# Moving the low part of the operand split, the residual bias add and the layer-norm scale, shift and store from the vector engine to GpSimd, with new semaphores and a separate statistics step

A Trainium2 kernel in raw Bass, reviewed for correctness before it was run.

## The reference

~~~python
import numpy as np
import jax
import jax.numpy as jnp
def _softmax(x, axis=-1):
    return jax.nn.softmax(x, axis=axis)
def _gelu(x):
    return jax.nn.gelu(x, approximate=True)
def _silu(x):
    return jax.nn.silu(x)
def _sigmoid(x):
    return jax.nn.sigmoid(x)
def _layernorm(x, axis=-1, eps=1e-05):
    m = jnp.mean(x, axis=axis, keepdims=True)
    v = jnp.var(x, axis=axis, keepdims=True)
    return (x - m) / jnp.sqrt(v + eps)
def _scatter_add(tgt, idx, src, axis=0):
    return tgt.at[idx].add(src)
def _segment_sum(src, seg, n):
    return jax.ops.segment_sum(src, seg, n)
kernel_name = 'mk_xattn_seq_d1_seqx_r4_8c71c4'
def setup_inputs(seed: int=0):
    np.random.seed(seed)
    _w = jnp.asarray
    def _rec_inputs():
        import jax
        import jax.numpy as jnp
        _rk = jax.random.key(seed)
        x = -0.0002928 + 1 * jax.random.normal(jax.random.fold_in(_rk, 1), (4, 512, 256), jnp.float32)
        _lenS = 512 - jax.random.randint(jax.random.fold_in(_rk, 7), (4,), 0, max(1, 512 // 4) + 1, jnp.int32)
        _lenS2 = 1024 - jax.random.randint(jax.random.fold_in(_rk, 8), (4,), 0, max(1, 1024 // 4) + 1, jnp.int32)
        _ctx_1024P = jax.random.normal(jax.random.fold_in(_rk, 11), (4, 16, 256), jnp.float32)
        _ctx_1024c = jax.random.dirichlet(jax.random.fold_in(_rk, 511), 0.3 * jnp.ones((16,), jnp.float32), (4, 1024))
        _ctx_1024t = jnp.einsum('bsk,bkd->bsd', _ctx_1024c, _ctx_1024P)
        _ctx_1024t = _ctx_1024t * jax.lax.rsqrt(jnp.mean(jnp.square(_ctx_1024t)) + 1e-12) * 0.953939
        ctx_1024 = -1.39393e-06 + 0.999914 * (_ctx_1024t + 0.3 * jax.random.normal(jax.random.fold_in(_rk, 611), (4, 1024, 256), jnp.float32))
        return (x, ctx_1024)
    x, ctx_1024 = _rec_inputs()
    def _L0_xattn_setup():
        import jax, jax.numpy as jnp
        import numpy as np
        B, S, SE, D, H, FF, E, K = (2, 512, 512, 256, 16, 1024, 8, 2)
        HD = D // H
        def _layernorm(x, g, b):
            m = x.mean(-1, keepdims=True)
            v = ((x - m) ** 2).mean(-1, keepdims=True)
            return (x - m) / jnp.sqrt(v + 1e-05) * g + b
        def _attn(q_in, k_in, v_in, wq, bq, wk, bk, wv, bv, wo, bo, causal):
            Bq, Sq, Dm = q_in.shape
            Sk = k_in.shape[1]
            Q = (q_in @ wq + bq).reshape(Bq, Sq, H, HD)
            Kp = (k_in @ wk + bk).reshape(Bq, Sk, H, HD)
            V = (v_in @ wv + bv).reshape(Bq, Sk, H, HD)
            scores = jnp.einsum('bqhd,bkhd->bhqk', Q, Kp) / jnp.sqrt(jnp.float32(HD))
            if causal:
                mask = jnp.tril(jnp.ones((Sq, Sk), bool))
                scores = jnp.where(mask, scores, -jnp.inf)
            a = jax.nn.softmax(scores, axis=-1)
            o = jnp.einsum('bhqk,bkhd->bqhd', a, V).reshape(Bq, Sq, Dm)
            return o @ wo + bo
        def _moe(x, rw, rb, w1, b1, w2, b2):
            T = x.shape[0] * x.shape[1]
            xf = x.reshape(T, D)
            router_weights = jax.nn.softmax(xf @ rw + rb, axis=-1)
            topw, topi = jax.lax.top_k(router_weights, K)
            topw = jax.nn.softmax(topw, axis=-1)
            combine = jnp.zeros((T, E), xf.dtype).at[jnp.arange(T)[:, None], topi].add(topw)
            h = jax.nn.gelu(jnp.einsum('td,edf->etf', xf, w1) + b1[:, None, :], approximate=False)
            eo = jnp.einsum('etf,efd->etd', h, w2) + b2[:, None, :]
            out = jnp.einsum('etd,te->td', eo, combine)
            return out.reshape(x.shape)
        key = jax.random.key(seed)
        ks = jax.random.split(key, 32)
        w = lambda k, shape: jax.random.normal(k, shape, jnp.float32) * 0.02
        inp = {'x': jax.random.normal(ks[0], (B, S, D), jnp.float32), 'encoder_output': jax.random.normal(ks[1], (B, SE, D), jnp.float32), 'sa_wq': w(ks[2], (D, D)), 'sa_bq': jnp.zeros((D,), jnp.float32), 'sa_wk': w(ks[3], (D, D)), 'sa_bk': jnp.zeros((D,), jnp.float32), 'sa_wv': w(ks[4], (D, D)), 'sa_bv': jnp.zeros((D,), jnp.float32), 'sa_wo': w(ks[5], (D, D)), 'sa_bo': jnp.zeros((D,), jnp.float32), 'ca_wq': w(ks[6], (D, D)), 'ca_bq': jnp.zeros((D,), jnp.float32), 'ca_wk': w(ks[7], (D, D)), 'ca_bk': jnp.zeros((D,), jnp.float32), 'ca_wv': w(ks[8], (D, D)), 'ca_bv': jnp.zeros((D,), jnp.float32), 'ca_wo': w(ks[9], (D, D)), 'ca_bo': jnp.zeros((D,), jnp.float32), 'ln1_g': jnp.ones((D,), jnp.float32), 'ln1_b': jnp.zeros((D,), jnp.float32), 'ln2_g': jnp.ones((D,), jnp.float32), 'ln2_b': jnp.zeros((D,), jnp.float32), 'ln3_g': jnp.ones((D,), jnp.float32), 'ln3_b': jnp.zeros((D,), jnp.float32), 'router_w': w(ks[10], (D, E)), 'router_b': jnp.zeros((E,), jnp.float32), 'e_w1': w(ks[11], (E, D, FF)), 'e_b1': jnp.zeros((E, FF), jnp.float32), 'e_w2': w(ks[12], (E, FF, D)), 'e_b2': jnp.zeros((E, D), jnp.float32)}
        return inp
    _L0_xattn_all = _L0_xattn_setup()
    _L0_xattn_in = {k: v for k, v in _L0_xattn_all.items() if k in ('sa_wq', 'sa_bq', 'sa_wk', 'sa_bk', 'sa_wv', 'sa_bv', 'sa_wo', 'sa_bo', 'ca_wq', 'ca_bq', 'ca_wk', 'ca_bk', 'ca_wv', 'ca_bv', 'ca_wo', 'ca_bo', 'ln1_g', 'ln1_b', 'ln2_g', 'ln2_b', 'ln3_g', 'ln3_b', 'router_w', 'router_b', 'e_w1', 'e_b1', 'e_w2', 'e_b2')}
    del _L0_xattn_all
    return {'x': x, 'ctx_1024': ctx_1024, 'L0_xattn_sa_wq': _L0_xattn_in['sa_wq'], 'L0_xattn_sa_bq': _L0_xattn_in['sa_bq'], 'L0_xattn_sa_wk': _L0_xattn_in['sa_wk'], 'L0_xattn_sa_bk': _L0_xattn_in['sa_bk'], 'L0_xattn_sa_wv': _L0_xattn_in['sa_wv'], 'L0_xattn_sa_bv': _L0_xattn_in['sa_bv'], 'L0_xattn_sa_wo': _L0_xattn_in['sa_wo'], 'L0_xattn_sa_bo': _L0_xattn_in['sa_bo'], 'L0_xattn_ca_wq': _L0_xattn_in['ca_wq'], 'L0_xattn_ca_bq': _L0_xattn_in['ca_bq'], 'L0_xattn_ca_wk': _L0_xattn_in['ca_wk'], 'L0_xattn_ca_bk': _L0_xattn_in['ca_bk'], 'L0_xattn_ca_wv': _L0_xattn_in['ca_wv'], 'L0_xattn_ca_bv': _L0_xattn_in['ca_bv'], 'L0_xattn_ca_wo': _L0_xattn_in['ca_wo'], 'L0_xattn_ca_bo': _L0_xattn_in['ca_bo'], 'L0_xattn_ln1_g': _L0_xattn_in['ln1_g'], 'L0_xattn_ln1_b': _L0_xattn_in['ln1_b'], 'L0_xattn_ln2_g': _L0_xattn_in['ln2_g'], 'L0_xattn_ln2_b': _L0_xattn_in['ln2_b'], 'L0_xattn_ln3_g': _L0_xattn_in['ln3_g'], 'L0_xattn_ln3_b': _L0_xattn_in['ln3_b'], 'L0_xattn_router_w': _L0_xattn_in['router_w'], 'L0_xattn_router_b': _L0_xattn_in['router_b'], 'L0_xattn_e_w1': _L0_xattn_in['e_w1'], 'L0_xattn_e_b1': _L0_xattn_in['e_b1'], 'L0_xattn_e_w2': _L0_xattn_in['e_w2'], 'L0_xattn_e_b2': _L0_xattn_in['e_b2']}
def reference(x, ctx_1024, L0_xattn_sa_wq, L0_xattn_sa_bq, L0_xattn_sa_wk, L0_xattn_sa_bk, L0_xattn_sa_wv, L0_xattn_sa_bv, L0_xattn_sa_wo, L0_xattn_sa_bo, L0_xattn_ca_wq, L0_xattn_ca_bq, L0_xattn_ca_wk, L0_xattn_ca_bk, L0_xattn_ca_wv, L0_xattn_ca_bv, L0_xattn_ca_wo, L0_xattn_ca_bo, L0_xattn_ln1_g, L0_xattn_ln1_b, L0_xattn_ln2_g, L0_xattn_ln2_b, L0_xattn_ln3_g, L0_xattn_ln3_b, L0_xattn_router_w, L0_xattn_router_b, L0_xattn_e_w1, L0_xattn_e_b1, L0_xattn_e_w2, L0_xattn_e_b2):
    import jax
    import jax.numpy as jnp
    def _L0_xattn_ref(x, encoder_output, sa_wq, sa_bq, sa_wk, sa_bk, sa_wv, sa_bv, sa_wo, sa_bo, ca_wq, ca_bq, ca_wk, ca_bk, ca_wv, ca_bv, ca_wo, ca_bo, ln1_g, ln1_b, ln2_g, ln2_b, ln3_g, ln3_b, router_w, router_b, e_w1, e_b1, e_w2, e_b2):
        import jax, jax.numpy as jnp
        import numpy as np
        B, S, SE, D, H, FF, E, K = (2, 512, 512, 256, 16, 1024, 8, 2)
        HD = D // H
        def _layernorm(x, g, b):
            m = x.mean(-1, keepdims=True)
            v = ((x - m) ** 2).mean(-1, keepdims=True)
            return (x - m) / jnp.sqrt(v + 1e-05) * g + b
        def _attn(q_in, k_in, v_in, wq, bq, wk, bk, wv, bv, wo, bo, causal):
            Bq, Sq, Dm = q_in.shape
            Sk = k_in.shape[1]
            Q = (q_in @ wq + bq).reshape(Bq, Sq, H, HD)
            Kp = (k_in @ wk + bk).reshape(Bq, Sk, H, HD)
            V = (v_in @ wv + bv).reshape(Bq, Sk, H, HD)
            scores = jnp.einsum('bqhd,bkhd->bhqk', Q, Kp) / jnp.sqrt(jnp.float32(HD))
            if causal:
                mask = jnp.tril(jnp.ones((Sq, Sk), bool))
                scores = jnp.where(mask, scores, -jnp.inf)
            a = jax.nn.softmax(scores, axis=-1)
            o = jnp.einsum('bhqk,bkhd->bqhd', a, V).reshape(Bq, Sq, Dm)
            return o @ wo + bo
        def _moe(x, rw, rb, w1, b1, w2, b2):
            T = x.shape[0] * x.shape[1]
            xf = x.reshape(T, D)
            router_weights = jax.nn.softmax(xf @ rw + rb, axis=-1)
            topw, topi = jax.lax.top_k(router_weights, K)
            topw = jax.nn.softmax(topw, axis=-1)
            combine = jnp.zeros((T, E), xf.dtype).at[jnp.arange(T)[:, None], topi].add(topw)
            h = jax.nn.gelu(jnp.einsum('td,edf->etf', xf, w1) + b1[:, None, :], approximate=False)
            eo = jnp.einsum('etf,efd->etd', h, w2) + b2[:, None, :]
            out = jnp.einsum('etd,te->td', eo, combine)
            return out.reshape(x.shape)
        x = _layernorm(x + _attn(x, x, x, sa_wq, sa_bq, sa_wk, sa_bk, sa_wv, sa_bv, sa_wo, sa_bo, True), ln1_g, ln1_b)
        x = _layernorm(x + _attn(x, encoder_output, encoder_output, ca_wq, ca_bq, ca_wk, ca_bk, ca_wv, ca_bv, ca_wo, ca_bo, False), ln2_g, ln2_b)
        x = _layernorm(x + _moe(x, router_w, router_b, e_w1, e_b1, e_w2, e_b2), ln3_g, ln3_b)
        return x
    x = _L0_xattn_ref(x, ctx_1024, L0_xattn_sa_wq, L0_xattn_sa_bq, L0_xattn_sa_wk, L0_xattn_sa_bk, L0_xattn_sa_wv, L0_xattn_sa_bv, L0_xattn_sa_wo, L0_xattn_sa_bo, L0_xattn_ca_wq, L0_xattn_ca_bq, L0_xattn_ca_wk, L0_xattn_ca_bk, L0_xattn_ca_wv, L0_xattn_ca_bv, L0_xattn_ca_wo, L0_xattn_ca_bo, L0_xattn_ln1_g, L0_xattn_ln1_b, L0_xattn_ln2_g, L0_xattn_ln2_b, L0_xattn_ln3_g, L0_xattn_ln3_b, L0_xattn_router_w, L0_xattn_router_b, L0_xattn_e_w1, L0_xattn_e_b1, L0_xattn_e_w2, L0_xattn_e_b2)
    return x
_drawn_inputs = setup_inputs
def setup_inputs(seed=0):
    import zlib
    import numpy as np
    out = dict(_drawn_inputs(seed))
    spreads = {'L0_xattn_sa_bq': (0.0, 0.8),
     'L0_xattn_sa_bk': (0.0, 0.8),
     'L0_xattn_sa_bv': (0.0, 0.1),
     'L0_xattn_sa_bo': (0.0, 0.1),
     'L0_xattn_ca_bq': (0.0, 0.8),
     'L0_xattn_ca_bk': (0.0, 0.8),
     'L0_xattn_ca_bv': (0.0, 0.1),
     'L0_xattn_ca_bo': (0.0, 0.1),
     'L0_xattn_ln1_g': (1.0, 0.2),
     'L0_xattn_ln1_b': (0.0, 0.1),
     'L0_xattn_ln2_g': (1.0, 0.2),
     'L0_xattn_ln2_b': (0.0, 0.1),
     'L0_xattn_ln3_g': (1.0, 0.2),
     'L0_xattn_ln3_b': (0.0, 0.1),
     'L0_xattn_router_b': (0.0, 0.1),
     'L0_xattn_e_b1': (0.0, 0.34),
     'L0_xattn_e_b2': (0.0, 0.1)}
    factors = {'L0_xattn_sa_wq': 8.0,
     'L0_xattn_sa_wk': 8.0,
     'L0_xattn_sa_wv': 4.033,
     'L0_xattn_ca_wq': 8.0,
     'L0_xattn_ca_wk': 8.0}
    for name, (base, spread) in spreads.items():
        noise = np.random.default_rng([zlib.crc32(name.encode()), seed]).standard_normal(out[name].shape)
        drawn = base * np.exp(spread * noise) if base else spread * noise
        out[name] = jnp.asarray(drawn.astype(out[name].dtype))
    for name, factor in factors.items():
        out[name] = (out[name] * factor).astype(out[name].dtype)
    return out
~~~

## The kernel before

This version passed the check below.

Parts that the change does not touch are left out, as marked.

~~~python
import concourse.bass as bass
from concourse import mybir
from contextlib import ExitStack
F32 = mybir.dt.float32
BF16 = mybir.dt.bfloat16
I32 = mybir.dt.int32
U32 = mybir.dt.uint32
ACT = mybir.ActivationFunctionType
ALU = mybir.AluOpType
X = mybir.AxisListType.X
P = 128
B, S, SE, D = 4, 512, 1024, 256
H, HD = 16, 16
E, FF = 8, 1024
DC, FC = D // P, FF // P
QT, ET = S // P, SE // P
TT = B * QT
TOK = B * S
G = 4
UNITS = H // G
EPS = 1e-5
NEG = -1e30
SCALE = HD ** -0.5
PARTS = 3
Q_PART = [0, 0, 0, 1, 1, 2]
K_PART = [0, 1, 2, 0, 1, 0]
NG = len(Q_PART)
KR = NG * HD
KM = KR + PARTS
SLOT_TILES = TOK * 2 // P + E
RING = 3
SPLITS = 10
CAP = TOK + P
ROW = D + 2
LAST_BATCH = TT - QT
# ... lines 36 to 40 left out
class Count:
# ... lines 42 to 47 left out
    def turns(self, of, amount, k=0):
        n = amount * (self.n // of + k)
        return n if self.register is None else self.register * (self.per // of * amount) + n
    def next(self):
        self.n += 1
        self.taken += 1
# ... lines 54 to 57 left out
    def enter(self, register):
        self.register, self.end = register, self.n + self.per
    def leave(self, runs):
        assert self.n == self.end + self.pad, (self.n, self.end, self.pad)
        self.n += (runs - 1) * (self.per + self.pad)
        self.register, self.end = None, None
def counted(ev):
    k = ev[0]
    if k == "split":
        return ["v", "split", "step", ("stack", ev[1])]
    return {"values": ["a"], "max": ["v"], "max_parts": ["step"] * 4, "max_rows": ["v", "rows"],
            "score": ["a"] + (["tile"] if k == "score" and ev[5] else []) + (["begun"] if k == "score" and ev[3] == 0 and ev[4][0] == 0 else []), "weigh": ["pv"], "o_out": ["unit"], "o_turn": ["v", "step"],
            "att_turn": ["a"] * DC, "norm_turn": ["a"] * DC, "out": ["v"] * (QT // 2) + ["out"] + ["step"] * (2 * QT - 1),
            "norm": ["norm"] + ["step"] * (QT + 2), "route": ["v"], "add_bias": ["step"], "load_x": ["load_x"],
            "load_ctx": ["load_ctx"], "load_res": ["load_res"], "turned": [], "experts_in": [], "constants": [], "rest_in": [], "cross_made": [], "choose": [], "place": ["v"]}[k]
class Counts:
    def __init__(self):
        names = ("v", "a", "split", "rows", "tile", "pv", "begun", "unit", "out", "norm", "step", "load_x", "load_ctx", "load_res") + tuple(
            ("stack", s) for s in range(SPLITS))
        per = {name: 0 for name in names}
        for ev in BODY:
            for name in counted(ev):
                per[name] += 1
# ... lines 81 to 88 left out
        assert self.rows.per % AHEAD_ROWS == 0 and all(c.per % 2 == 0 for c in (self.split, self.tile, self.unit, self.pv))
    def do(self, step, ev, where):
        names = counted(ev)
        want = {name: self.named[name].taken + names.count(name) for name in names}
# ... lines 93 to 100 left out
AHEAD_ROWS = 4
LOOPED = 2
# ... lines 103 to 135 left out
LEAD = 14
AHEAD = 6.0
def max_weight(ev):
    if ev[0] == "max_parts":
        return 2.0
# ... lines 141 to 188 left out
SELF = [(0, u) for u in range(UNITS)]
CROSS = [(1, u) for u in range(UNITS)]
def fixed(b):
    return lambda r: b
SELF_IN = [("split", 0), ("split", 2), ("split", 1), ("split", 3), ("values", 0, 0), ("values", 0, 1)]
def make_steps():
    first_max = with_rows([e for u in range(UNITS) for e in max_steps(0, u)])
    per_batch = [e for k, u in SELF + CROSS[1:] + CROSS[:1] for e in max_steps(k, u)]
    all_max = with_rows(max_steps(1, 0) + per_batch * (B - 1) + [e for u in range(1, UNITS) for e in max_steps(1, u)])
    per = len(per_batch) + len(SELF + CROSS)
    cut = len(max_steps(1, 0)) + 1 + LEAD
    start = [("load_x", fixed(0)), ("load_ctx", fixed(0)), ("load_res", fixed(0))] + SELF_IN + [("constants",), ("load_x", fixed(1))]
    early = len(max_steps(0, 0)) + 5
    start += first_max[:early] + [("rest_in",), ("add_bias",)]
    pieces = {(0, 1): [("split", 4)], (0, 2): [("split", 5)], (1, 0): [("values", 1, 0)], (1, 2): [("values", 1, 1)], (2, 0): [("values", 1, 2)]}
    start += attention_steps(SELF, pieces, first_max[early:], held=0)
    start += [("cross_made",), ("att_turn", 0), ("split", 0), ("out", 0), ("load_res", fixed(1)), ("split", 2), ("norm", 0, fixed(0)), ("norm_turn", 0), ("turned",),
              ("split", 8), ("split", 1), ("split", 3), ("values", 0, 0), ("values", 0, 1)] + all_max[:cut]
    def run(kinds, maxima, before, after_self, nxt, self_next, c_tile, s_tile, loads):
        units = CROSS[:1] + (SELF if kinds else []) + CROSS[1:]
        u1 = 1 + (UNITS if kinds else 0)
        p = {}
        def put(n, kt, *e):
            p.setdefault((n, kt), []).extend(e)
        put(0, 0, ("split", 9))
        put(0, 1, ("values", 1, 3), *loads["x"])
        if before:
            put(0, 1, ("att_turn", 1))
            put(0, 2, ("out", 1, c_tile))
        put(0, 3 if kinds else 1, ("split", 6))
        if before:
            put(0, 4, ("norm", 1, c_tile))
        put(0, 5 if kinds else 2, ("split", 7), *loads["ctx"])
        if before:
            put(0, 6, ("norm_turn", 1))
            put(0, 7, ("turned",), ("route", c_tile))
        if not kinds:
            put(0, 2, ("experts_in",))
            put(1, 1, ("choose",))
            put(1, 3, ("place",))
        if kinds:
            put(2, 0, ("add_bias",))
        if kinds:
            put(u1, 2, ("att_turn", 0))
            put(u1, 3, ("out", 0), *loads["res"])
            put(u1, 5, ("norm", 0, s_tile))
            put(u1, 7, ("norm_turn", 0))
            put(u1 + 1, 0, ("turned",), ("split", 8))
            put(u1 + 1, 1, ("split", 4))
            put(u1 + 1, 2, ("split", 5))
            if self_next:
                put(u1 + 1, 4, ("split", 0))
                put(u1 + 1, 5, ("split", 2))
                put(u1 + 1, 6, ("split", 1))
# ... lines 243 to 250 left out
               lambda r: (B - 1) - r * (B - 1),
               lambda r: r + 1,
               {"x": [("load_x", lambda r: r + 2)], "ctx": [("load_ctx", lambda r: r + 1)], "res": [("load_res", lambda r: r + 2)]})
    assert all_max[cut:cut + per] == all_max[cut + per:cut + 2 * per]
    at = cut + 2 * per
    end = at + per
    rest = run(True, all_max[at:end], True, True, True, False, fixed(1), fixed(3),
               {"x": [], "ctx": [("load_ctx", fixed(3))], "res": []})
    rest += run(False, all_max[end:], True, False, False, False, fixed(2), None, {"x": [], "ctx": [], "res": []})
    rest += [("att_turn", 1), ("out", 1, fixed(3)), ("norm", 1, fixed(3)), ("norm_turn", 1), ("turned",), ("route", fixed(3))]
    return start, body, rest
START, BODY, REST = make_steps()
def decoder_layer(nc, a, out):
    ctx = ExitStack()
    with ctx:
        def sb(name, shape, dt=F32):
            return ctx.enter_context(nc.sbuf_tensor(name, shape, dt))
        def sem(name):
            return ctx.enter_context(nc.semaphore(name))
        parts_dram = nc.dram_tensor("parts_scratch", (SPLITS, PARTS, P, S), BF16).ap()
        max_dram = nc.dram_tensor("max_scratch", (2, PARTS, G * S), BF16).ap()
        slots_dram = nc.dram_tensor("slots_in", (E * CAP, ROW), F32).ap()
        y_dram = nc.dram_tensor("token_out", (3 * TOK + P, D), F32).ap()
# ... lines 274 to 294 left out
        v_bank = [ctx.enter_context(nc.psum_tensor(f"v_bank{i}", [P, 512], F32)) for i in range(RING)]
        a_bank = [ctx.enter_context(nc.psum_tensor(f"a_bank{i}", [P, 512], F32)) for i in range(RING)]
        o_bank = [ctx.enter_context(nc.psum_tensor(f"o_bank{i}", [P, 512], F32)) for i in range(2)]
# ... lines 298 to 311 left out
        part_out = [sem("part_out0"), sem("part_out1")]
        stack_in = [sem(f"stack_in{s}") for s in range(SPLITS)]
        maxp_ready = sem("maxp_ready")
        maxt_out = sem("maxt_out")
        max_in = [sem(f"max_in{i}") for i in range(AHEAD_ROWS)]
        pv_done = sem("pv_done")
        o_out = sem("o_out")
        mean_ready, rstd_ready = sem("mean_ready"), sem("rstd_ready")
        y_ready = sem("y_ready")
        dve_step = sem("dve_step")
        pool_step = sem("pool_step")
        passed = sem("passed")
        att_ctx = ExitStack()
        def sba(name, shape, dt=F32):
            return att_ctx.enter_context(nc.sbuf_tensor(name, shape, dt))
        w = {n: sba("w_" + n, [P, DC, D]) for n in ("sa_wq", "sa_wk", "sa_wv", "sa_wo", "ca_wq", "ca_wk", "ca_wv", "ca_wo")}
        router_w = sba("w_router", [P, DC, E])
        bias = {n: sba("b_" + n, [P, DC]) for n in ("sa_bq", "sa_bk", "sa_bv", "ca_bq", "ca_bk", "ca_bv")}
        out_b = sba("out_b", [P, 2, D])
# ... lines 331 to 356 left out
        FIRST_LOADS = 3 + 6
        N_LOADS = 5 + 1 + 2 + 6 + 1
# ... lines 359 to 372 left out
        def load_weights(sp, e, i):
            sp.dma_start(w1[i][:, :, :], a["e_w1"][bass.ds(e, 1)].rearrange("o (c p) n -> p (o c) n", p=P)).then_inc(w_in[i], 16)
            sp.dma_start(w2[i][:, :, :], a["e_w2"][bass.ds(e, 1)].rearrange("o (c p) n -> p (o c) n", p=P)).then_inc(w_in[i], 16)
        ONE_PAIR = float.fromhex("0x1.007f000000000p+0")
        def ones_rows(stack):
            return stack[KR:KM, :, :].rearrange("p h t -> p (h t)").bitcast(F32)
        class Routing:
# ... lines 380 to 406 left out
            def place(self, step, bank):
# ... lines 408 to 418 left out
                step(vec.reduce_sum(self.slot_f, self.picked, X))
                vec.tensor_copy(x2_all[:, self.t0:self.t0 + n, D + 1], self.idx_f[:, 0, :]).then_inc(slots_ready, 1)
                return vec.tensor_copy(self.slot_i, self.slot_f)
        early = Routing(xres[:, :, :].rearrange("p q d -> p (q d)"), 0, LAST_BATCH)
        CASTS = 8
        @block.sync
        def _(sp):
# ... lines 426 to 430 left out
            for n in ("ca_wk", "ca_wv", "sa_wo", "ca_wq", "ca_wo"):
                sp.dma_start(w[n][:, :, :], a[n].rearrange("(c p) n -> p c n", p=P)).then_inc(const_in, 16)
            sp.dma_start(router_w[:, :, :], a["router_w"].rearrange("(c p) n -> p c n", p=P)).then_inc(const_in, 16)
            for i, n in enumerate(("sa_bo", "ca_bo")):
                sp.dma_start(out_b[:, i, :], a[n].rearrange("(o n) -> o n", o=1).to_broadcast([P, D])).then_inc(const_in, 16)
            for i, n in enumerate(("ln1_g", "ln1_b", "ln2_g", "ln2_b", "ln3_g", "ln3_b")):
                sp.dma_start(ln_gb[:, i, :], a[n].rearrange("(o n) -> o n", o=1).to_broadcast([P, D])).then_inc(const_in, 16)
            sp.dma_start(router_b[:, :], a["router_b"].rearrange("(o n) -> o n", o=1).to_broadcast([P, E])).then_inc(const_in, 16)
            for i in range(2):
                sp.sem_inc(part_out[i], 16)
            sp.sem_inc(maxt_out, 16)
            c = Counts()
            def step(ev, where):
                k, args = ev[0], ev[1:]
                if k == "split":
                    s = args[0]
                    i, stored = c.split.n % 2, c.split.turns(2, 16, 1) + 16
                    c.split.next()
                    sp.wait_ge(split_done, c.split.at())
                    sp.dma_start(parts_dram[s].rearrange("j p t -> p j t"), parts[i][:, :, :]).then_inc(part_out[i], 16)
                    sp.wait_ge(part_out[i], stored)
                    sp.sem_inc(passed, 1)
# ... lines 453 to 468 left out
                    sp.dma_start(max_dram[i].rearrange("j (c t) -> (j c) t", t=P), max_t[:, :]).then_inc(maxt_out, 16)
                    sp.wait_ge(maxt_out, c.rows.at() * 16 + 16)
                    sp.dma_start(q_stack[kind][KR:KM, G * u:G * (u + 1), :].rearrange("p h t -> p (h t)"), max_dram[i]).then_inc(max_in[n], 16)
            walk(sp, c, step)
        @block.gpsimd
        def _(pool):
            c = Counts()
            def step(ev, where):
                k, args = ev[0], ev[1:]
                if k == "out":
                    c.out.next()
                if k == "load_x":
                    if c.v.n:
                        pool.wait_ge(v_full, c.v.at())
                        pool.wait_ge(a_full, c.a.at())
                    pool.dma_start(xt[:, :, :], xt_d[:, :, bass.ds(args[0](where.r) * S, S)]).then_inc(xt_in, 16)
                elif k == "load_ctx":
                    if c.v.n:
                        pool.wait_ge(v_full, c.v.at())
                        pool.wait_ge(a_full, c.a.at())
                    pool.dma_start(ctxt[:, :, :], ctx_d[:, :, bass.ds(args[0](where.r) * SE, SE)]).then_inc(ctx_in, 16)
                elif k == "constants":
                    nc.gpsimd.memset(y[1][:, :, :], 0.0).then_inc(const_made, 1)
                    nc.gpsimd.memset(neg_half[:, :], -0.5).then_inc(const_made, 1)
                    nc.gpsimd.memset(ident[:, :], 0.0).then_inc(const_made, 1)
                    nc.gpsimd.memset(mask_q[:, :], 0.0).then_inc(const_made, 1)
                    nc.gpsimd.memset(mask_k[:, :], 0.0).then_inc(const_made, 1)
                    nc.gpsimd.memset(before_b[:, :], 1.0).then_inc(const_made, 1)
                    nc.gpsimd.memset(ones_b[:, :], 1.0).then_inc(const_made, 1)
                    nc.gpsimd.iota(expert_i[:, :], [[1, E]], base=0, channel_multiplier=0).then_inc(const_made, 1)
                    nc.gpsimd.iota(token_i[:, :], [[P, TT]], base=0, channel_multiplier=1).then_inc(const_made, 1)
                    pool.wait_ge(const_made, 9)
                    nc.gpsimd.affine_select(out=ident[:, :], in_=ident[:, :], compare_op=ALU.not_equal, fill=1.0, base=0,
# ... lines 502 to 507 left out
                                            pattern=[[1, P]], channel_multiplier=-1).then_inc(const_made, 1)
                    pool.wait_ge(const_made, 13)
                    nc.gpsimd.memset(ones_rows(k_stack[1]), ONE_PAIR).then_inc(const_made, 1)
                    pool.wait_ge(const_made, 14)
                    nc.gpsimd.memset(v_ext[1][:, :, :, HD:HD + 1], 1.0).then_inc(const_made, 1)
                    nc.gpsimd.memset(v_ext[1][:, :, :, HD + 1:], 0.0).then_inc(const_made, 1)
                    nc.gpsimd.memset(x2_all[:, TT - QT:TT, 0:D], 0.0).then_inc(const_made, 1)
                elif k == "place":
                    pool.wait_ge(slots_ready, 2)
                    for t in range(LAST_BATCH):
                        for kk in range(2):
                            pool.indirect_dma_start(out=slots_dram, out_offset=bass.IndirectOffsetOnAxis(ap=early.slot_i[:, kk, t:t + 1], axis=0),
                                                    in_=x2_all[:, t, :], in_offset=None).then_inc(scattered, 16)
                    pool.wait_ge(scattered, 16 * 2 * LAST_BATCH)
                elif k == "load_res":
                    pool.dma_start(xres[:, :, :], x_d[:, bass.ds(args[0](where.r) * QT, QT), :]).then_inc(x_in, 16)
                elif k == "out":
                    pool.wait_ge(mean_ready, c.out.at())
                    pool.sem_inc(passed, 1)
                    nc.gpsimd.tensor_scalar(rstd[:, :], mv[:, :, 1], EPS, None, ALU.add).then_inc(pool_step, 1)
                    pool.wait_ge(pool_step, c.out.at())
                    nc.gpsimd.tensor_tensor(rstd[:, :], rstd[:, :], neg_half[:, :], ALU.pow).then_inc(rstd_ready, 1)
            walk(pool, c, step)
        @block.tensor
        def _(pe):
            pe.wait_ge(first_in, 16 * FIRST_LOADS)
# ... lines 534 to 550 left out
            def stacks_ready(kind, u):
                for s in ((u // 2, 2 + u // 2) if kind == 0 else (4 + 2 * (u // 2), 5 + 2 * (u // 2), 8 + u // 2)):
                    pe.wait_ge(stack_in[s], c.stack[s].at() * (16 * NG))
            def step(ev, where):
                k, args = ev[0], ev[1:]
                if k == "split":
                    s = args[0]
                    wname, src, _, ch, t0 = projection(s)
                    if s == 0:
                        pe.wait_ge(xt_in, c.load_x.at() * 16)
                    elif s == 4:
                        pe.wait_ge(ctx_in, c.load_ctx.at() * 16)
# ... lines 563 to 647 left out
                elif k == "norm_turn":
                    pe.wait_ge(y_ready, c.norm.at())
                    transpose_y(args[0])
                    norm_in_o_t = c.a.at(RING)
# ... lines 652 to 657 left out
                elif k == "rest_in":
                    pe.wait_ge(const_in, 16 * N_LOADS)
                    pe.wait_ge(const_cast, CASTS)
                elif k == "cross_made":
                    pe.wait_ge(const_made, 17)
                elif k == "place":
                    bank, n = v_next()
                    pe.wait_ge(route, chosen(1))
                    early.rank(bank).then_inc(v_full, n)
                elif k == "route":
# ... lines 668 to 676 left out
        def _(sc):
# ... lines 678 to 686 left out
            def to_o_t(bname=None):
                for ch in range(DC):
                    bank, n = a_job()
                    kw = {"bias": bias[bname][:, ch:ch + 1]} if bname else {}
                    nc.scalar.activation(o_t[:, ch, :], bank[:, :], ACT.Identity, **kw).then_inc(a_free, n)
            def step(ev, where):
                k, args = ev[0], ev[1:]
                if k == "split":
# ... lines 695 to 700 left out
                    sc.wait_ge(v_full, c.v.at())
                    nc.scalar.activation(parts[i][:, 0, :], bank[:, :], ACT.Identity, bias=bias[bname][:, ch:ch + 1]).then_inc(high_done, 1)
                elif k == "values":
                    kind, pair = args
# ... lines 705 to 707 left out
                elif k == "score":
                    kind, u, kt, js, last_of_tile = args
                    q0 = 0 if kind else kt * P
                    if js[0] == 0:
                        sc.wait_ge(pv_done, c.tile.at(1))
                    bank, n = a_job()
                    nc.scalar.activation(probs[c.tile.n % 2][:, js[0]:js[-1] + 1, q0:S],
# ... lines 715 to 728 left out
        def _(dve):
            dve.wait_ge(first_in, 16 * FIRST_LOADS)
            dve.sem_inc(v_free, RING)
            c = Counts()
            def own(*instructions):
                for ins in instructions:
                    ins.then_inc(dve_step, 1)
# ... lines 736 to 743 left out
            def route_step(*instructions):
                for ins in instructions:
                    ins.then_inc(route, 1)
                    routed[0] += 1
                dve.wait_ge(route, routed[0])
            def step(ev, where):
                k, args = ev[0], ev[1:]
                if k == "split":
                    _, _, bname, ch, _ = projection(args[0])
                    bank = v_bank[c.v.n % RING]
                    n = c.v.next()
                    p, r = parts[c.split.n % 2], rest[c.split.n % 2]
                    c.split.next()
                    dve.wait_ge(high_done, c.split.at())
                    nc.vector.scalar_tensor_tensor(out=r[:, :], in0=bank[:, :], scalar=bias[bname][:, ch:ch + 1], in1=p[:, 0, :],
                                                   op0=ALU.add, op1=ALU.subtract).then_inc(v_free, n)
                    dve.wait_ge(v_free, c.v.at(RING))
                    own(nc.vector.tensor_copy(p[:, 1, :], r[:, :]))
                    nc.vector.tensor_tensor(p[:, 2, :], r[:, :], p[:, 1, :], ALU.subtract).then_inc(split_done, 1)
                elif k == "max":
                    kind, u, js, q, half = args
                    n = S if kind else (q + 1) * P
                    bank, inc = v_job()
                    nc.vector.reduce_max(max_raw[:, js[0]:js[-1] + 1, q, half], bank[:, 0:len(js) * n].rearrange("p (j t) -> p j t", j=len(js)),
                                         X).then_inc(v_free, inc)
                elif k == "max_parts":
                    dve.wait_ge(v_free, c.v.at(RING))
                    raw = max_raw[:, :, :, :].rearrange("p j q h -> p (j q) h")
# ... lines 772 to 777 left out
                    own(nc.vector.tensor_copy(max_p[:, 1, :], max_r[:, :]))
                    nc.vector.tensor_tensor(max_p[:, 2, :], max_r[:, :], max_p[:, 1, :], ALU.subtract).then_inc(maxp_ready, 1)
                elif k == "max_rows":
                    bank, n = v_job()
                    c.rows.next()
                    dve.wait_ge(maxt_out, c.rows.at() * 16)
                    nc.vector.tensor_copy(max_t[:, :], bank[0:PARTS * G * QT, 0:P // 2].bitcast(BF16)).then_inc(v_free, n)
                elif k == "o_turn":
                    kind, u = args
                    dve.wait_ge(v_free, c.v.at(RING))
                    bank, n = v_job()
                    heads = bank[:, :].rearrange("p (q h e) -> p q h e", q=QT, e=2 * HD)
                    own(nc.vector.reciprocal(recip[:, :, :], heads[:, :, :, HD]))
                    nc.vector.tensor_tensor(y[kind][:, :, G * HD * u:G * HD * (u + 1)].rearrange("p q (h d) -> p q h d", d=HD),
                                            heads[:, :, :, 0:HD], recip[:, :, :].unsqueeze(3).to_broadcast([P, QT, G, HD]),
                                            ALU.mult).then_inc(v_free, n)
                elif k == "add_bias":
                    dve.wait_ge(x_in, c.load_res.at() * 16)
                    own(nc.vector.tensor_tensor(xres[:, :, :], xres[:, :, :], out_b[:, 0:1, :].to_broadcast([P, QT, D]), ALU.add))
                elif k == "out":
                    kind = args[0]
                    for pair in range(QT // 2):
                        bank, n = v_job()
                        old = x2_all[:, bass.ds(args[1](where.r) * QT + 2 * pair, 2), 0:D] if kind else xres[:, 2 * pair:2 * pair + 2, :]
                        nc.vector.tensor_tensor(y[kind][:, 2 * pair:2 * pair + 2, :], bank[:, :].rearrange("p (t d) -> p t d", d=D),
                                                old, ALU.add).then_inc(v_free, n)
                    dve.wait_ge(v_free, c.v.at(RING))
                    own(*[nc.vector.bn_stats(stats[:, q, :], y[kind][:, q, :]) for q in range(QT)])
                    dve.sem_inc(passed, 1)
                    c.out.next()
                    for q in range(QT):
                        ins = nc.vector.bn_aggr(mv[:, q, :], stats[:, q, :])
                        if q < QT - 1:
                            ins.then_inc(dve_step, 1)
                            c.step.next()
                        else:
                            ins.then_inc(mean_ready, 1)
                    dve.wait_ge(dve_step, c.step.at())
                    dve.wait_ge(mean_ready, c.out.at())
                elif k == "norm":
                    kind, tile = args[0], args[1](where.r)
                    yk = y[kind]
                    c.norm.next()
                    dve.wait_ge(rstd_ready, c.norm.at())
                    own(*[nc.vector.tensor_scalar(yk[:, q, :], yk[:, q, :], mv[:, q, 0:1], rstd[:, q:q + 1], ALU.subtract, ALU.mult)
                          for q in range(QT)])
                    gam, bet = (ln_gb[:, 2 * kind + i:2 * kind + i + 1, :].to_broadcast([P, QT, D]) for i in range(2))
                    own(nc.vector.tensor_tensor(yk[:, :, :], yk[:, :, :], gam, ALU.mult))
                    nc.vector.tensor_tensor(yk[:, :, :], yk[:, :, :], bet, ALU.add).then_inc(y_ready, 1)
                    dve.wait_ge(y_ready, c.norm.at())
                    dst = x2_all[:, bass.ds(tile * QT, QT), 0:D]
                    if kind:
                        dve.sem_inc(passed, 1)
                        own(nc.vector.tensor_copy(dst, yk[:, :, :]))
                    else:
                        own(nc.vector.tensor_tensor(dst, yk[:, :, :], out_b[:, 1:2, :].to_broadcast([P, QT, D]), ALU.add))
                elif k == "constants":
                    dve.wait_ge(const_made, 10)
                    nc.vector.tensor_copy(ident_b[:, :], ident[:, :]).then_inc(const_cast, 1)
                    nc.vector.memset(ones_rows(k_stack[0]), ONE_PAIR).then_inc(const_cast, 1)
                    nc.vector.memset(v_ext[0][:, :, :, HD:HD + 1], 1.0).then_inc(const_cast, 1)
                    nc.vector.memset(v_ext[0][:, :, :, HD + 1:], 0.0).then_inc(const_cast, 1)
                elif k == "rest_in":
                    dve.wait_ge(const_in, 16 * N_LOADS)
                    nc.vector.tensor_copy(expert_no[:, :], expert_i[:, :]).then_inc(const_cast, 1)
                    nc.vector.tensor_copy(x2_all[:, :, D], token_i[:, :]).then_inc(const_cast, 1)
                    dve.wait_ge(const_cast, 6)
                    nc.vector.tensor_scalar(expert_row[:, :], expert_no[:, :], float(CAP), None, ALU.mult).then_inc(const_cast, 1)
                    nc.vector.tensor_scalar(expert_end[:, :], expert_no[:, :], float(CAP), None, ALU.mult).then_inc(const_cast, 1)
                    dve.wait_ge(const_cast, CASTS)
                elif k == "cross_made":
# ... lines 849 to 859 left out
                elif k == "route":
                    bank, n = v_job()
                    nc.vector.tensor_tensor(logits[:, bass.ds(args[0](where.r) * QT, QT), :], bank[:, 0:QT * E].rearrange("p (q e) -> p q e", e=E),
                                            router_b[:, :].unsqueeze(1).to_broadcast([P, QT, E]), ALU.add).then_inc(v_free, n)
            walk(dve, c, step)
        blocks.close()
# ... lines 866 to 916 left out
        HB = 4
        h_bank = [a_bank[0], a_bank[1], a_bank[2], v_bank[0]]
        t_bank, y_bank = v_bank[1], v_bank[2]
        LAST = E // 2 - 1
# ... lines 921 to 933 left out
        def _(sp):
            sp.dma_start(b1[:, :], a["e_b1"]).then_inc(moe_const, 16)
            sp.dma_start(b2[:, :, :], a["e_b2"].rearrange("(o e) n -> o e n", o=1).to_broadcast([P, E, D])).then_inc(moe_const, 16)
            sp.wait_ge(pads_ready, 1)
            sp.wait_ge(counts_ready, 1)
            for e in range(E):
                end = sp.value_load(end_i[0:1, e:e + 1], min_val=e * CAP, max_val=e * CAP + TOK)
                sp.dma_start(slots_dram[bass.ds(end, P), :], pad_rows[:, :]).then_inc(pads_out, 16)
            sp.wait_ge(pads_out, 16 * E)
            sp.wait_ge(counts_ready, 2)
            def load_tile(g, row):
                sp.dma_start(x_slots[:, bass.ds(g, 1), :].rearrange("p o d -> p (o d)"), slots_dram[bass.ds(row, P), :]).then_inc(x_in_slots, 16)
                sp.wait_ge(x_in_slots, g * 16 + 16)
                sp.sem_inc(passed, 1)
            for e in range(2):
                expert_tiles(sp, e, load_tile, row=True)
            with sp.Fori(0, LAST) as pair:
                for i in range(2):
                    sp.wait_ge(y_full, sp.value_load(first_i[0:1, bass.ds(2 * pair + i + 1, 1)], min_val=0, max_val=SLOT_TILES))
                    sp.sem_inc(passed, 1)
                    load_weights(sp, 2 * pair + i + 2, i)
# ... lines 955 to 968 left out
            for n in range(TT // QT):
                sp.wait_ge(fin_ready, n + 1)
                sp.dma_start(out_view[:, n * QT:(n + 1) * QT, :], x2_all[:, n * QT:(n + 1) * QT, 0:D]).then_inc(out_done, 16)
            sp.wait_ge(out_done, 16 * TT // QT)
        @block.gpsimd
        def _(pool):
            nc.gpsimd.memset(pad_rows[:, :], 0.0).then_inc(moe_made, 1)
            nc.gpsimd.iota(pad_i[:, :], [[0, 1]], base=2 * TOK, channel_multiplier=1).then_inc(moe_made, 1)
            pool.wait_ge(moe_made, 2)
            nc.gpsimd.tensor_copy(pad_rows[:, D:D + 1], pad_i[:, :]).then_inc(pads_ready, 1)
            pool.wait_ge(slots_ready, 4)
            for t in range(TT - QT, TT):
                for k in range(2):
                    pool.indirect_dma_start(out=slots_dram, out_offset=bass.IndirectOffsetOnAxis(ap=late.slot_i[:, k, t - late.t0:t - late.t0 + 1], axis=0),
                                            in_=x2_all[:, t, :], in_offset=None).then_inc(scattered_late, 16)
            pool.wait_ge(scattered_late, 16 * 2 * QT)
            pool.wait_ge(counts_ready, 1)
            pool.sem_inc(counts_ready, 1)
            def tile(g):
                pool.wait_ge(to_ready, g + 1)
                pool.wait_ge(y_evac, g + 2)
# ... lines 990 to 995 left out
        def _(pe):
            pe.wait_ge(route, chosen(2))
            late.rank(v_bank[0]).then_inc(rank_full, 1)
            def transpose_row(g):
# ... lines 1000 to 1004 left out
            transpose_row(0)
            def tile(i, g):
                pe.wait_ge(xcol_ready, g + 1)
                for f in range(FC):
# ... lines 1009 to 1024 left out
        def _(sc):
# ... lines 1026 to 1034 left out
            with sc.Fori(0, E // 2) as pair:
                for i in range(2):
                    e = 2 * pair + i
                    def tile(g):
                        for f in range(FC):
                            sc.wait_ge(h_full, g * FC + f + 1)
                            nc.scalar.activation(hidden[:, f, :], h_bank[f % HB][:, 0:P], ACT.Gelu,
                                                 bias=b1[:, bass.ds(e * FC + f, 1)]).then_inc(gelu_done, 1)
                    expert_tiles(sc, e, tile)
            for n in range(TT // QT):
                sc.wait_ge(var_ready, n + 1)
                nc.scalar.activation(rstd[:, :], rstd[:, :], ACT.Sqrt).then_inc(root_ready, 1)
                sc.wait_ge(move_ready, n + 1)
                for q in range(QT):
                    t = n * QT + q
                    nc.scalar.activation(x2_all[:, t, 0:D], x2_all[:, t, 0:D], ACT.Identity, bias=shift_m[:, q:q + 1],
                                         scale=rstd[:, q:q + 1]).then_inc(normed, 1)
        @block.vector
        def _(dve):
            dve.sem_inc(y_evac, 1)
            nc.vector.memset(ones_f[:, :], 1.0).then_inc(route, 1)
            done = [chosen(1) + placed(1) + 1]
            def step(*instructions):
                for ins in instructions:
                    ins.then_inc(route, 1)
                    done[0] += 1
                dve.wait_ge(route, done[0])
            late.choose(step)
            assert done[0] == chosen(2)
# ... lines 1064 to 1076 left out
            step(nc.vector.tensor_tensor(shifted[:, :, :], logits[:, :, :], top_val[:, :, 0:1].to_broadcast([P, TT, E]), ALU.subtract))
            nc.vector.tensor_tensor(second[:, :], top_val[:, :, 1], top_val[:, :, 0], ALU.subtract).then_inc(shift_ready, 1)
            dve.wait_ge(exp_ready, 2)
            step(nc.vector.reduce_sum(exp_sum[:, :], exps[:, :, :], X))
            step(nc.vector.reciprocal(exp_sum[:, :], exp_sum[:, :]))
            step(nc.vector.tensor_tensor(prob_step[:, :], second[:, :], exp_sum[:, :], ALU.mult))
            nc.vector.tensor_tensor(prob_step[:, :], prob_step[:, :], exp_sum[:, :], ALU.subtract).then_inc(step_ready, 1)
            dve.wait_ge(w_ready, 1)
            step(nc.vector.tensor_scalar(top_w[:, 1, :], prob_step[:, :], 1.0, None, ALU.add))
# ... lines 1086 to 1088 left out
            def copy_column(g):
                dve.wait_ge(t_full, g + 1)
                nc.vector.tensor_copy(x_col[:, :, :], t_bank[:, 0:D].rearrange("p (c t) -> p c t", c=DC)).then_inc(xcol_ready, 1)
            def copy_row(g):
                dve.wait_ge(x_in_slots, g * 16 + 16)
                dve.sem_inc(passed, 1)
                nc.vector.tensor_copy(x_row[:, :], x_slots[:, bass.ds(g, 1), 0:D].rearrange("p o d -> p (o d)")).then_inc(row_ready, 1)
            copy_row(0)
            copy_column(0)
# ... lines 1098 to 1150 left out
_INS = ["x", "xT", "ctxT"] + [f"{k}_{n}" for k in ("sa", "ca") for n in ("wq", "bq", "wk", "bk", "wv", "bv", "wo", "bo")] + [
    "ln1_g", "ln1_b", "ln2_g", "ln2_b", "ln3_g", "ln3_b", "router_w", "router_b", "e_w1", "e_b1", "e_w2", "e_b2"]
def kernel(**inputs):
# ... lines 1154 to 1164 left out
    for name in _INS:
        v = _np.ascontiguousarray(given[name])
        arrays[f"in_{name}"] = v
        aps[name] = nc.dram_tensor(f"in_{name}", v.shape, _mybir.dt.from_np(v.dtype), kind="ExternalInput").ap()
    out = nc.dram_tensor("out", (TOK, D), _mybir.dt.float32, kind="ExternalOutput").ap()
# ... lines 1170 to 1173 left out
~~~

## The change

The change takes elementwise work off the vector engine, which carries the maxima, the splits and the norms of the attention phase. GpSimd now computes the third bf16 part of each split, adds the output bias to the residual, and does the gamma, beta and store steps of the first two layer norms. The old `out` event is divided into `out` and `stats`. Five semaphores are new: `middle_done`, `bias_added`, `centred` and `kept` carry hand-overs between the two engines, and `scaled` orders GpSimd's own steps.

~~~diff
--- before.py
+++ after.py
@@ -63,13 +63,13 @@
         self.register, self.end = None, None
 def counted(ev):
     k = ev[0]
     if k == "split":
-        return ["v", "split", "step", ("stack", ev[1])]
+        return ["v", "split", ("stack", ev[1])]
     return {"values": ["a"], "max": ["v"], "max_parts": ["step"] * 4, "max_rows": ["v", "rows"],
             "score": ["a"] + (["tile"] if k == "score" and ev[5] else []) + (["begun"] if k == "score" and ev[3] == 0 and ev[4][0] == 0 else []), "weigh": ["pv"], "o_out": ["unit"], "o_turn": ["v", "step"],
-            "att_turn": ["a"] * DC, "norm_turn": ["a"] * DC, "out": ["v"] * (QT // 2) + ["out"] + ["step"] * (2 * QT - 1),
-            "norm": ["norm"] + ["step"] * (QT + 2), "route": ["v"], "add_bias": ["step"], "load_x": ["load_x"],
+            "att_turn": ["a"] * DC, "norm_turn": ["a"] * DC, "out": ["v"] * (QT // 2), "stats": ["out"] + ["step"] * (2 * QT - 1),
+            "norm": ["norm"], "route": ["v"], "add_bias": [], "load_x": ["load_x"],
             "load_ctx": ["load_ctx"], "load_res": ["load_res"], "turned": [], "experts_in": [], "constants": [], "rest_in": [], "cross_made": [], "choose": [], "place": ["v"]}[k]
 class Counts:
     def __init__(self):
         names = ("v", "a", "split", "rows", "tile", "pv", "begun", "unit", "out", "norm", "step", "load_x", "load_ctx", "load_res") + tuple(
@@ -201,9 +201,9 @@
     early = len(max_steps(0, 0)) + 5
     start += first_max[:early] + [("rest_in",), ("add_bias",)]
     pieces = {(0, 1): [("split", 4)], (0, 2): [("split", 5)], (1, 0): [("values", 1, 0)], (1, 2): [("values", 1, 1)], (2, 0): [("values", 1, 2)]}
     start += attention_steps(SELF, pieces, first_max[early:], held=0)
-    start += [("cross_made",), ("att_turn", 0), ("split", 0), ("out", 0), ("load_res", fixed(1)), ("split", 2), ("norm", 0, fixed(0)), ("norm_turn", 0), ("turned",),
+    start += [("cross_made",), ("att_turn", 0), ("split", 0), ("out", 0), ("stats", 0), ("load_res", fixed(1)), ("split", 2), ("norm", 0, fixed(0)), ("norm_turn", 0), ("turned",),
               ("split", 8), ("split", 1), ("split", 3), ("values", 0, 0), ("values", 0, 1)] + all_max[:cut]
     def run(kinds, maxima, before, after_self, nxt, self_next, c_tile, s_tile, loads):
         units = CROSS[:1] + (SELF if kinds else []) + CROSS[1:]
         u1 = 1 + (UNITS if kinds else 0)
@@ -213,9 +213,9 @@
         put(0, 0, ("split", 9))
         put(0, 1, ("values", 1, 3), *loads["x"])
         if before:
             put(0, 1, ("att_turn", 1))
-            put(0, 2, ("out", 1, c_tile))
+            put(0, 2, ("out", 1, c_tile), ("stats", 1))
         put(0, 3 if kinds else 1, ("split", 6))
         if before:
             put(0, 4, ("norm", 1, c_tile))
         put(0, 5 if kinds else 2, ("split", 7), *loads["ctx"])
@@ -229,9 +229,9 @@
         if kinds:
             put(2, 0, ("add_bias",))
         if kinds:
             put(u1, 2, ("att_turn", 0))
-            put(u1, 3, ("out", 0), *loads["res"])
+            put(u1, 3, ("out", 0), ("stats", 0), *loads["res"])
             put(u1, 5, ("norm", 0, s_tile))
             put(u1, 7, ("norm_turn", 0))
             put(u1 + 1, 0, ("turned",), ("split", 8))
             put(u1 + 1, 1, ("split", 4))
@@ -256,9 +256,9 @@
     end = at + per
     rest = run(True, all_max[at:end], True, True, True, False, fixed(1), fixed(3),
                {"x": [], "ctx": [("load_ctx", fixed(3))], "res": []})
     rest += run(False, all_max[end:], True, False, False, False, fixed(2), None, {"x": [], "ctx": [], "res": []})
-    rest += [("att_turn", 1), ("out", 1, fixed(3)), ("norm", 1, fixed(3)), ("norm_turn", 1), ("turned",), ("route", fixed(3))]
+    rest += [("att_turn", 1), ("out", 1, fixed(3)), ("stats", 1), ("norm", 1, fixed(3)), ("norm_turn", 1), ("turned",), ("route", fixed(3))]
     return start, body, rest
 START, BODY, REST = make_steps()
 def decoder_layer(nc, a, out):
     ctx = ExitStack()
@@ -317,8 +317,12 @@
         pv_done = sem("pv_done")
         o_out = sem("o_out")
         mean_ready, rstd_ready = sem("mean_ready"), sem("rstd_ready")
         y_ready = sem("y_ready")
+        middle_done = sem("middle_done")
+        bias_added = sem("bias_added")
+        centred, scaled = sem("centred"), sem("scaled")
+        kept = sem("kept")
         dve_step = sem("dve_step")
         pool_step = sem("pool_step")
         passed = sem("passed")
         att_ctx = ExitStack()
@@ -474,9 +478,9 @@
         def _(pool):
             c = Counts()
             def step(ev, where):
                 k, args = ev[0], ev[1:]
-                if k == "out":
+                if k == "stats":
                     c.out.next()
                 if k == "load_x":
                     if c.v.n:
                         pool.wait_ge(v_full, c.v.at())
@@ -513,16 +517,43 @@
                     nc.gpsimd.memset(v_ext[1][:, :, :, HD + 1:], 0.0).then_inc(const_made, 1)
                     nc.gpsimd.memset(x2_all[:, TT - QT:TT, 0:D], 0.0).then_inc(const_made, 1)
                 elif k == "place":
                     pool.wait_ge(slots_ready, 2)
+                    pool.wait_ge(kept, c.norm.at())
                     for t in range(LAST_BATCH):
                         for kk in range(2):
                             pool.indirect_dma_start(out=slots_dram, out_offset=bass.IndirectOffsetOnAxis(ap=early.slot_i[:, kk, t:t + 1], axis=0),
                                                     in_=x2_all[:, t, :], in_offset=None).then_inc(scattered, 16)
                     pool.wait_ge(scattered, 16 * 2 * LAST_BATCH)
+                elif k == "split":
+                    i = c.split.n % 2
+                    c.split.next()
+                    pool.wait_ge(middle_done, c.split.at())
+                    nc.gpsimd.tensor_tensor(parts[i][:, 2, :], rest[i][:, :], parts[i][:, 1, :], ALU.subtract).then_inc(split_done, 1)
+                elif k == "rest_in":
+                    pool.wait_ge(const_in, 16 * N_LOADS)
+                elif k == "add_bias":
+                    pool.wait_ge(x_in, c.load_res.at() * 16)
+                    nc.gpsimd.tensor_tensor(xres[:, :, :], xres[:, :, :], out_b[:, 0:1, :].to_broadcast([P, QT, D]), ALU.add).then_inc(bias_added, 1)
+                elif k == "norm":
+                    kind, tile = args[0], args[1](where.r)
+                    yk = y[kind]
+                    c.norm.next()
+                    gam, bet = (ln_gb[:, 2 * kind + i:2 * kind + i + 1, :].to_broadcast([P, QT, D]) for i in range(2))
+                    pool.wait_ge(centred, c.norm.at() * QT)
+                    nc.gpsimd.tensor_tensor(yk[:, :, :], yk[:, :, :], gam, ALU.mult).then_inc(scaled, 1)
+                    pool.wait_ge(scaled, c.norm.at())
+                    nc.gpsimd.tensor_tensor(yk[:, :, :], yk[:, :, :], bet, ALU.add).then_inc(y_ready, 1)
+                    pool.wait_ge(y_ready, c.norm.at())
+                    pool.sem_inc(passed, 1)
+                    dst = x2_all[:, bass.ds(tile * QT, QT), 0:D]
+                    if kind:
+                        nc.gpsimd.tensor_copy(dst, yk[:, :, :]).then_inc(kept, 1)
+                    else:
+                        nc.gpsimd.tensor_tensor(dst, yk[:, :, :], out_b[:, 1:2, :].to_broadcast([P, QT, D]), ALU.add).then_inc(kept, 1)
                 elif k == "load_res":
                     pool.dma_start(xres[:, :, :], x_d[:, bass.ds(args[0](where.r) * QT, QT), :]).then_inc(x_in, 16)
-                elif k == "out":
+                elif k == "stats":
                     pool.wait_ge(mean_ready, c.out.at())
                     pool.sem_inc(passed, 1)
                     nc.gpsimd.tensor_scalar(rstd[:, :], mv[:, :, 1], EPS, None, ALU.add).then_inc(pool_step, 1)
                     pool.wait_ge(pool_step, c.out.at())
@@ -757,10 +788,9 @@
                     dve.wait_ge(high_done, c.split.at())
                     nc.vector.scalar_tensor_tensor(out=r[:, :], in0=bank[:, :], scalar=bias[bname][:, ch:ch + 1], in1=p[:, 0, :],
                                                    op0=ALU.add, op1=ALU.subtract).then_inc(v_free, n)
                     dve.wait_ge(v_free, c.v.at(RING))
-                    own(nc.vector.tensor_copy(p[:, 1, :], r[:, :]))
-                    nc.vector.tensor_tensor(p[:, 2, :], r[:, :], p[:, 1, :], ALU.subtract).then_inc(split_done, 1)
+                    nc.vector.tensor_copy(p[:, 1, :], r[:, :]).then_inc(middle_done, 1)
                 elif k == "max":
                     kind, u, js, q, half = args
                     n = S if kind else (q + 1) * P
                     bank, inc = v_job()
@@ -783,25 +813,27 @@
                     dve.wait_ge(maxt_out, c.rows.at() * 16)
                     nc.vector.tensor_copy(max_t[:, :], bank[0:PARTS * G * QT, 0:P // 2].bitcast(BF16)).then_inc(v_free, n)
                 elif k == "o_turn":
                     kind, u = args
+                    if u == 0 and c.norm.n:
+                        dve.wait_ge(kept, c.norm.at())
                     dve.wait_ge(v_free, c.v.at(RING))
                     bank, n = v_job()
                     heads = bank[:, :].rearrange("p (q h e) -> p q h e", q=QT, e=2 * HD)
                     own(nc.vector.reciprocal(recip[:, :, :], heads[:, :, :, HD]))
                     nc.vector.tensor_tensor(y[kind][:, :, G * HD * u:G * HD * (u + 1)].rearrange("p q (h d) -> p q h d", d=HD),
                                             heads[:, :, :, 0:HD], recip[:, :, :].unsqueeze(3).to_broadcast([P, QT, G, HD]),
                                             ALU.mult).then_inc(v_free, n)
-                elif k == "add_bias":
-                    dve.wait_ge(x_in, c.load_res.at() * 16)
-                    own(nc.vector.tensor_tensor(xres[:, :, :], xres[:, :, :], out_b[:, 0:1, :].to_broadcast([P, QT, D]), ALU.add))
                 elif k == "out":
                     kind = args[0]
+                    dve.wait_ge(*((kept, c.norm.at()) if kind else (bias_added, c.load_res.at())))
                     for pair in range(QT // 2):
                         bank, n = v_job()
                         old = x2_all[:, bass.ds(args[1](where.r) * QT + 2 * pair, 2), 0:D] if kind else xres[:, 2 * pair:2 * pair + 2, :]
                         nc.vector.tensor_tensor(y[kind][:, 2 * pair:2 * pair + 2, :], bank[:, :].rearrange("p (t d) -> p t d", d=D),
                                                 old, ALU.add).then_inc(v_free, n)
+                elif k == "stats":
+                    kind = args[0]
                     dve.wait_ge(v_free, c.v.at(RING))
                     own(*[nc.vector.bn_stats(stats[:, q, :], y[kind][:, q, :]) for q in range(QT)])
                     dve.sem_inc(passed, 1)
                     c.out.next()
@@ -814,24 +846,14 @@
                             ins.then_inc(mean_ready, 1)
                     dve.wait_ge(dve_step, c.step.at())
                     dve.wait_ge(mean_ready, c.out.at())
                 elif k == "norm":
-                    kind, tile = args[0], args[1](where.r)
-                    yk = y[kind]
+                    kind = args[0]
                     c.norm.next()
                     dve.wait_ge(rstd_ready, c.norm.at())
-                    own(*[nc.vector.tensor_scalar(yk[:, q, :], yk[:, q, :], mv[:, q, 0:1], rstd[:, q:q + 1], ALU.subtract, ALU.mult)
-                          for q in range(QT)])
-                    gam, bet = (ln_gb[:, 2 * kind + i:2 * kind + i + 1, :].to_broadcast([P, QT, D]) for i in range(2))
-                    own(nc.vector.tensor_tensor(yk[:, :, :], yk[:, :, :], gam, ALU.mult))
-                    nc.vector.tensor_tensor(yk[:, :, :], yk[:, :, :], bet, ALU.add).then_inc(y_ready, 1)
-                    dve.wait_ge(y_ready, c.norm.at())
-                    dst = x2_all[:, bass.ds(tile * QT, QT), 0:D]
-                    if kind:
-                        dve.sem_inc(passed, 1)
-                        own(nc.vector.tensor_copy(dst, yk[:, :, :]))
-                    else:
-                        own(nc.vector.tensor_tensor(dst, yk[:, :, :], out_b[:, 1:2, :].to_broadcast([P, QT, D]), ALU.add))
+                    for q in range(QT):
+                        nc.vector.tensor_scalar(y[kind][:, q, :], y[kind][:, q, :], mv[:, q, 0:1], rstd[:, q:q + 1], ALU.subtract,
+                                                ALU.mult).then_inc(centred, 1)
                 elif k == "constants":
                     dve.wait_ge(const_made, 10)
                     nc.vector.tensor_copy(ident_b[:, :], ident[:, :]).then_inc(const_cast, 1)
                     nc.vector.memset(ones_rows(k_stack[0]), ONE_PAIR).then_inc(const_cast, 1)
~~~

## The check

The check is the build for the chip, then a run in the instruction-level simulator with its race detector on. The run must end, and the outputs must be finite and agree with the reference within bounds. The ways it can end:

A. it passes
B. a data race: two accesses to the same memory (SBUF, PSUM or DRAM) that nothing orders, a PSUM bank conflict among them
C. a semaphore race: a wait that different increments can meet, or an increment or clear that is not ordered with a wait and can change what the wait sees
D. deadlock or hang: instructions wait on each other for ever, whether the build finds the cycle, the simulator stops, or the run times out
E. NaN or inf turns up in an output or on the way
F. wrong values: finite, but they differ from the reference by more than the check allows
G. a read of memory that was never written or still holds another tile's data, or an access out of bounds
H. the build refuses the kernel: no space, an operand or instruction that the hardware rules do not allow, or a check of the builder such as low-precision accumulation
I. the chip stops the program with an error

## The review, before the run

**Split buffers.** The vector engine writes `rest[i]` and `parts[i][:, 1, :]`. GpSimd waits on `middle_done`, writes part 2 and raises `split_done`.

The danger is the next vector write of `rest[i]`, two splits later. The vector engine first waits on `high_done`. ScalarE raises that after refilling `parts[i]`, which needs the store counted in `part_out[i]`. SP issues that store after `sp.wait_ge(split_done, c.split.at())`, so GpSimd's read is finished. ScalarE's own wait is not shown, but the initial `sp.sem_inc(part_out[i], 16)` only makes sense with it. The parity `c.split.n % 2` survives the loop because `split.per` is asserted even.

**y[kind].** The order is the vector engine's `tensor_scalar`, then GpSimd multiply, add and store, with the PE transposing after `y_ready`. GpSimd waits for `c.norm.at() * QT`, and four `centred` increments per norm match it. Its dependent steps wait on `scaled` and `y_ready`. This respects the Trainium skill's "GPSIMD Engine Reference", which says that consecutive Pool instructions are no barrier.

The next writer is `o_turn`, which at `u == 0` waits for `kept`. For y[1], `norm` is at (0, 4), before the output of cross unit 0 is turned. For y[0], all self units come later. In START `c.norm.n` is 0 and no wait is needed.

**mv and rstd.** The vector engine no longer waits for its own `tensor_scalar` reads. GpSimd rewrites `rstd` only in a later `stats`, after its `centred` wait. Before the next `bn_aggr`, the vector engine has waited on `kept`, in `out` of kind 1 or in an intervening `o_turn`.

**xres.** At `out` of kind 0 the wait is `bias_added >= c.load_res.at()`. At successive uses the loads number 1, 2, 3, 4 and the adds 1, 2, 3, 4: START has one add, BODY one in each of two trips, REST one. `load_res` follows `stats`, where GpSimd waits on `mean_ready`; that increment follows the `v_free` wait covering the residual reads. The routing scratch over `xres` starts after the fourth `bias_added` wait.

**x2_all.** `out` of kind 1 waits for `kept` over all earlier norms. `place` waits for eight: one in START, four in BODY, three in REST before it. Writes to columns 0:D do not overlap the token and expert-number columns.

**Counts.** `split` loses one step, `norm` loses QT + 2 and `add_bias` loses one, matching the removed `own` calls. `stats` keeps 4 + 3 = 7 = 2*QT - 1. Each new semaphore, and the moved `split_done` and `y_ready`, is shown with one incrementing engine, so no wait has competing increments.

**Deadlock.** All engines walk one event list and every new wait points to the same or an earlier event. GpSimd now does four splits before `constants`. The visible split path needs only `first_in`, `xt_in` and the ring, not `const_made`. A hidden `const_made` wait in an engine prologue would close a cycle, but constants have their own event.

**Operands.** GpSimd touches no PSUM: `rest`, `parts`, `xres`, `y`, `x2_all`, `out_b` and `ln_gb` are SBUF. GpSimd waits `const_in` for all 15 loads in `rest_in`, ahead of `add_bias`. The broadcasts are ordinary three-dimensional patterns. The fp32 minus bf16 subtraction and the norm arithmetic are unchanged.

**Least trusted place.** The ninth `kept`, after the last norm, is waited on by nobody. The expert phase then scatters those rows from `x2_all`. The boundary at `blocks.close()` orders this. The old kernel already leaned on the boundary: the last `route` write to `logits` has no visible wait before `late.choose`. The boundary must therefore wait for completion, and GpSimd should be covered too.

A 84%, B 6%, C 2%, D 3%, E 0.5%, F 1%, G 0.5%, H 2.5%, I 0.5%.

Forecast: A.

## The result

The version passed the check.

## Which parts matter

Each of these was run through the same check:

- the change without its part at lines 517 to 524 (from `for t in range(LAST_BATCH):`) of the kernel before: read memory that it had not written, or went out of bounds ("RuntimeError: Attempt to read data for sbuf tensor mv (id: 22) accessed memory that's uninitialized")
- the change without its part at lines 794 to 833 (from `elif k == "add_bias":`) of the kernel before: was refused by the build ("AssertionError: (6, 4, 0) /   line 759, in decoder_layer: @block.vector /   line 896, in _: walk(dve, c, step)")

## Why

The version passed with the race detector on, so every conflicting pair the run exercised was ordered. The two runs with a part left out bear on one thing. The new event list, `counted` and the branches on GpSimd and on the vector engine must change together.

**The out/stats pairing on GpSimd.** The change moves `c.out.next()` under `if k == "stats":` and, in another part, the branch to `elif k == "stats":`. Without the second part the old `elif k == "out":` branch stays, but the count now advances only at `stats`.

At the first `out`, `pool.wait_ge(mean_ready, c.out.at())` therefore asks for a count that has not moved. That is presumably zero, since `at` is left out. GpSimd then reads `mv[:, :, 1]` before any `bn_aggr`, which fits the reported uninitialised read of `mv`. That run also lacked the only visible increment of `split_done`. The hang this would bring was not seen, because the read failed first.

**The pairing on the vector engine.** Without its part, the vector engine still calls `c.out.next()` in its `out` branch, while `counted` gives that count to `stats`. The build stopped with `(6, 4, 0)`, the form of the assertion in `leave`.

The count `out` fits if an engine that does not handle an event is advanced past it. START then gives 2 instead of 1, the expected end is 2 + 2 = 4, and BODY adds 4 to reach 6. The lines of `do` that would prove this are left out. In the full change `stats` counts 4 + 3 = 7 steps, and the steps removed for `split`, `norm` and `add_bias` match the removed `own` calls.

**y[kind].** The vector engine raises `centred` four times per norm, and GpSimd waits for `c.norm.at() * QT`. GpSimd's own chain waits on `scaled` and `y_ready`. The next writer, `o_turn` at `u == 0`, waits on `kept`. Dropping that wait would leave the store's read of `y[1]` unordered with the next unit's write, as far as the printed waits go; `y[0]` is also covered by the `kept` wait in `out` of kind 1. Neither was run.

**x2_all.** In `out` of kind 1 the vector engine reads rows that GpSimd stored, and waits on `kept` first. The wait in `place` asks for 8: one norm in START, four over two BODY trips, three in REST. That wait was among what the first cut took away, but the failure came earlier, so its need is not shown by a run.

**xres.** GpSimd adds the bias after `x_in`, and the vector engine waits for `bias_added` at `c.load_res.at()`. Loads and adds both stand at 1, 2, 3 and 4 at the four uses. The next load stands after the GpSimd `mean_ready` wait, which follows the vector engine's reads through `v_free`.

**Split parts.** GpSimd writes part 2 after `middle_done`, and SP stores after `split_done`. Reuse two splits later rests on `part_out` and a ScalarE wait that is left out.

**Not settled.** No run removes a single new wait, so the need for each comes from reading. The ninth `kept` has no visible waiter. What orders the last store before the expert phase's scatter may be the block boundary, or GpSimd's own `pool.wait_ge(moe_made, 2)` ahead of the scatter, which waits for two later GpSimd instructions. The pass shows only that the order held.

## On a chip

A simulator pass does not show whether the move saves time: the Trainium skill's "GPSIMD Engine Reference" gives a two-input add on GpSimd as about twice as slow as on VectorE, and its "SBUF — State Buffer" says that a VectorE instruction with two SBUF inputs and a GpSimd instruction that reads SBUF contend for a shared port, so that the one that starts second waits for the other to finish. That these GpSimd operations, the fp32 minus bf16 subtraction among them, round on a chip as in the simulator rests on nothing shown.

## The review in hindsight

The forecast was right. What decided it was matching each buffer that changed engine with a wait for its next reader and next writer: `kept` for `y` and `x2_all`, `bias_added` for `xres`, and `middle_done` followed by `split_done` for the parts. It also counted the waits through START, two trips of BODY and REST, down to the 8 at `place`.

The check that "`stats` keeps 4 + 3 = 7 = 2*QT - 1" covered the `step` count of the new event. The second cut, on the account above, failed on the `out` count, which has no line in the review.

One gap is real. The review never looked at the GpSimd `c.out.next()` that moved to `stats` apart from the branch using it. The first cut, which took away other code too, failed in the way expected when the `mean_ready` wait is asked one count too low. The code was visible in the diff and should have had a line.

The place named as least trusted, the ninth `kept`, held. The review took that on the older code's reliance on the same boundary, and no run isolates it.

## What to carry to other kernels

When one event in a shared schedule is divided in two, check on every engine that each count's advance, the branch that uses it and its entry in the table of counts stand at the same event. A count advanced after a wait that expects it advanced can make that wait pass too early, which fits the uninitialised read of `mv`. When elementwise work moves to GpSimd, also check for a semaphore wait between dependent GpSimd instructions, as this kernel has with `scaled` and `y_ready`: the Trainium skill's "GPSIMD Engine Reference" says that consecutive Pool instructions do not order the cores against each other.
